# A change to a kernel

A Trainium2 kernel in Tile. Each change is traced through the code before it is run; then its result is given, and at the end why.

## The inputs

From the reference program:

~~~python
kernel_name = 'mk_gnn_resnorm_d1_gnn_160_9e9229'
def setup_inputs(seed: int = 0):
    np.random.seed(seed)
    _w = jnp.asarray
    def _rec_inputs():
        import jax
        import jax.numpy as jnp
        _gk = jax.random.key(seed)
        x = -1.686e-05 + 1 * jax.random.normal(jax.random.fold_in(_gk, 1), (50000, 160), jnp.float32)
        _s = jax.random.randint(jax.random.fold_in(_gk, 2), (800000,), 0, 50000, jnp.int32)
        _d = jax.random.randint(jax.random.fold_in(_gk, 3), (800000,), 0, 50000, jnp.int32)
        _loop = jnp.arange(50000, dtype=jnp.int32)
        src = jnp.concatenate([_s, _d, _loop])
        dst = jnp.concatenate([_d, _s, _loop])
        _o = jnp.argsort(dst, stable=True)
        src = src[_o]
        dst = dst[_o]
        edge_attr_4 = (-0.000107899 + 1.00008 * jax.random.normal(jax.random.fold_in(_gk, 11), (1650000, 4), jnp.float32))
        return x, src, dst, edge_attr_4
    x, src, dst, edge_attr_4 = _rec_inputs()
    def _L0_gnn_setup():
        import jax, jax.numpy as jnp
        import numpy as np
        N, E = (50000, 800000)
        MUL0, MUL1 = (64, 32)
        D = MUL0 + 3 * MUL1
        INV3 = float(1.0 / np.sqrt(3.0))
        INV6 = float(1.0 / np.sqrt(6.0))
        C0 = float(1.0 / np.sqrt(MUL0 + MUL1))
        C1 = float(np.sqrt(3.0 / (MUL0 + 2 * MUL1)))
        LIN_S = float(1.0 / np.sqrt(MUL0))
        LIN_V = float(1.0 / np.sqrt(MUL1))
        key = jax.random.key(seed)
        ks = jax.random.split(key, 10)
        x = jax.random.normal(ks[0], (N, D), dtype=jnp.float32)
        sh = jax.random.normal(ks[1], (E, 4), dtype=jnp.float32)
        edge_index = jax.random.randint(ks[2], (2, E), 0, N, dtype=jnp.int64)
        W1 = jax.random.normal(ks[3], (MUL0, MUL0), dtype=jnp.float32)
        W2 = jax.random.normal(ks[4], (MUL1, MUL0), dtype=jnp.float32)
        W3 = jax.random.normal(ks[5], (MUL0, MUL1), dtype=jnp.float32)
        W4 = jax.random.normal(ks[6], (MUL1, MUL1), dtype=jnp.float32)
        W5 = jax.random.normal(ks[7], (MUL1, MUL1), dtype=jnp.float32)
        Ws = jax.random.normal(ks[8], (MUL0, MUL0), dtype=jnp.float32)
        Wv = jax.random.normal(ks[9], (MUL1, MUL1), dtype=jnp.float32)
        return {'x': x, 'sh': sh, 'W1': W1, 'W2': W2, 'W3': W3, 'W4': W4, 'W5': W5, 'Ws': Ws, 'Wv': Wv, 'edge_index': edge_index}
    _L0_gnn_all = _L0_gnn_setup()
    _L0_gnn_in = {k: v for k, v in _L0_gnn_all.items() if k in ('W1', 'W2', 'W3', 'W4', 'W5', 'Ws', 'Wv', )}
    del _L0_gnn_all
    return {
        "x": x,
        "src": src,
        "dst": dst,
        "edge_attr_4": edge_attr_4,
        "L0_gnn_W1": _L0_gnn_in["W1"],
        "L0_gnn_W2": _L0_gnn_in["W2"],
        "L0_gnn_W3": _L0_gnn_in["W3"],
        "L0_gnn_W4": _L0_gnn_in["W4"],
        "L0_gnn_W5": _L0_gnn_in["W5"],
        "L0_gnn_Ws": _L0_gnn_in["Ws"],
        "L0_gnn_Wv": _L0_gnn_in["Wv"],
    }
~~~

## The kernel

This version passes the check below. Parts that the changes do not touch are left out, as marked.

~~~python
import math
from collections import deque
from contextlib import ExitStack
from functools import partial
import concourse.bass as bass
import concourse.tile as tile
from concourse import mybir
from concourse._compat import with_exitstack
from concourse.bass import ds
from concourse.masks import make_identity
F32 = mybir.dt.float32
I32 = mybir.dt.int32
BF16 = mybir.dt.bfloat16
U8 = mybir.dt.uint8
AF = mybir.ActivationFunctionType
ALU = mybir.AluOpType
AX = mybir.AxisListType
ET = mybir.EngineType
PSUM = bass.MemoryType.PSUM
LANDED = mybir.DependencyInfo(mybir.DependencyClass.Sync, mybir.DependencyReason.DATA)
P = 128
MUL0, MUL1 = 64, 32
D = MUL0 + 3 * MUL1
NK = 4
EPS = 1e-5
HALF = 0.5
# ... lines 27 to 30 left out
LIN_S = 1.0 / math.sqrt(MUL0)
LIN_V = 1.0 / math.sqrt(MUL1)
W = 32
QG = P // W
FB = P // NK
ND = D // FB
PG = 3
SG = 21
HEAD = 63
BP = 2
SB = 4
RP = 128
RS = 16
KM = 31
AHEAD = 3
SUMS = 3
def plan(n_nodes, n_edges):
    nblk = 125
    assert n_nodes % nblk == 0
    assert W == FB
    nb = n_nodes // nblk
    again = 9
    per_unit = P * n_nodes / n_edges
# ... lines 54 to 57 left out
    row = group * P + math.floor(per_unit * group * (1 - n_nodes / n_edges))
# ... lines 59 to 66 left out
def tile_gnn_resnorm(ctx: ExitStack, tc: tile.TileContext, x, src, dst, attr, W1, W2, W3, W4, W5, Ws, Wv, out, n_edges):
    nc = tc.nc
    N = x.shape[0]
    NBLK, NB, GA, G, NU, NG, L, NH, NR, FAR = plan(N, n_edges)
    EH = NH * G * P
    degree = n_edges / N
    const = ctx.enter_context(tc.tile_pool(name="const", bufs=1))
    dram = ctx.enter_context(tc.tile_pool(name="dram", bufs=1, space=bass.MemoryType.DRAM))
    ident = const.tile([P, P], F32, name="ident")
    make_identity(nc, ident)
    eps_t = const.tile([P, 1], F32, name="eps_t")
    nc.gpsimd.memset(eps_t, EPS * HALF * HALF)
    slots = const.tile([P, P], F32, name="slots")
    nc.gpsimd.iota(slots, pattern=[[1, P]], base=0, channel_multiplier=0, allow_small_or_imprecise_dtypes=True)
    BVd = dram.tile([D, NK * D], F32, name="BVd")
    BWk = const.tile([P, ND, D], F32, name="BWk")
    more = const.tile([1, 2], I32, name="more")
# ... lines 84 to 86 left out
    def weights(wp, psum):
        BS = wp.tile([MUL0, NK, D], F32, name="BS")
        BV = wp.tile([MUL1, 3, NK, D], F32, name="BV")
# ... lines 90 to 92 left out
        for name, w in (("W1", W1), ("W2", W2), ("W3", W3), ("W4", W4), ("W5", W5), ("Ws", Ws), ("Wv", Wv)):
            wsb[name] = wp.tile(list(w.shape), F32, name=name)
            nc.scalar.dma_start(wsb[name], w)
        def product(a, b):
            ra, ca = wsb[a].shape
            cb = wsb[b].shape[1]
            pt = psum.tile([ca, ra], F32, name="pt", tag="misc")
            nc.tensor.transpose(pt, wsb[a], ident[:ra, :ra])
            at = wp.tile([ca, ra], F32, name=f"{a}T")
            nc.vector.tensor_copy(at, pt)
            pp = psum.tile([ra, cb], F32, name="pp", tag="misc")
            nc.tensor.matmul(pp, at, wsb[b], start=True, stop=True)
            return pp
        def vec(rows, i):
            return rows[:, MUL0:D].rearrange("p (w i) -> p w i", i=3)[:, :, i]
# ... lines 108 to 127 left out
    def norm1(pool, ph, xt, n):
        y = pool.tile([P, D], F32, name="y")
        nc.vector.scalar_tensor_tensor(y[:n], ph, 0.0, xt, op0=ALU.max, op1=ALU.add)
        st = pool.tile([P, 6], F32, name="st")
        nc.vector.bn_stats(st[:n], y[:n])
        mv = pool.tile([P, 2], F32, name="mv")
        nc.vector.bn_aggr(mv[:n], st[:n])
        return y, mv
    def norm2(pool, mv, n):
        rstd = pool.tile([P, 1], F32, name="rstd")
        nc.scalar.activation(rstd[:n], mv[:n, 1:2], AF.Sqrt, bias=eps_t[:n])
        return rstd
    def norm3(o, y, mv, rstd, n):
        nc.vector.reciprocal(rstd[:n], rstd[:n])
        nc.vector.tensor_scalar(o[:n], y[:n], mv[:n, 0:1], rstd[:n], op0=ALU.subtract, op1=ALU.mult)
        return o
    def near(g):
        p = g * G * P
        return p / degree if p <= EH else EH / degree + (p - EH) / (degree - 1)
    nblocks = math.ceil(N / P)
    S = SB * P
# ... lines 149 to 154 left out
    NSC = math.ceil(NG / SG)
# ... lines 156 to 161 left out
    NSEG = seg_of[-1] + 1
    assert seg_of == sorted(seg_of) and set(seg_of) == set(range(NSEG)) and NSEG * S >= nblocks * P
    TW = max(h - k * S for h, k in zip(high, seg_of)) + W
    first_of = [seg_of.index(k) for k in range(NSEG)]
    last_of = [max(g for g in range(NG) if low[g] < (b + 1) * P) for b in range(nblocks)]
    with tc.tile_pool(name="once", bufs=1) as once, tc.tile_pool(name="raw", bufs=2) as rawp, \
            tc.tile_pool(name="idx", bufs=2) as idxp, tc.tile_pool(name="rows", bufs=4) as rowp, \
            tc.tile_pool(name="hots", bufs=1) as hotp, tc.tile_pool(name="ops", bufs=AHEAD + 1) as op, tc.tile_pool(name="sums", bufs=2) as sump, \
            tc.tile_pool(name="ring", bufs=2) as ringp, tc.tile_pool(name="node", bufs=6) as np_, \
            tc.tile_pool(name="ahead", bufs=6) as aheadp, \
            tc.tile_pool(name="psC", bufs=1, space=PSUM) as psC, tc.tile_pool(name="psK", bufs=1, space=PSUM) as psK, \
            tc.tile_pool(name="psP", bufs=1, space=PSUM) as psP, tc.tile_pool(name="psA", bufs=SUMS, space=PSUM) as psA, \
            tc.tile_pool(name="psM", bufs=1, space=PSUM) as psM, ExitStack() as later_pools:
        spotp, ownp = (later_pools.enter_context(tc.tile_pool(name=name, bufs=bufs))
                       for name, bufs in (("spot", 3), ("own", 2)))
        extremes = once.tile([P, 2, NSC], F32, name="extremes")
        count_ = once.tile([1, SG], F32, name="count")
        nc.gpsimd.iota(count_, pattern=[[1, SG]], base=0, channel_multiplier=0, allow_small_or_imprecise_dtypes=True)
        dev = once.tile([1, SG], F32, name="dev")
        nc.vector.memset(dev, 0.0)
        bank = psC.tile([P, 4, P], F32, name="bank")
        slotsP = bank[:, 0, :]
        nc.vector.tensor_copy(slotsP, slots)
        shareP, sumP = bank[:, 3, 64:64 + NK], bank[:, 3, 96:96 + BP * P // W]
        dq = nc.sync
        begun = []
        def load(s):
            g0 = s * SG
            ng = min(NG, g0 + SG) - g0
            u0, f0 = (g0 * G, g0) if s + 1 < NSC else ((g0 + ng) * G - P, g0 + ng - W)
            at = (g0 * G - u0, g0 - f0, ng)
            def fetch(to, what, c):
                rows = what.rearrange("(u i q) -> i u q", u=P, i=NK)
                dq.dma_start(to, rows)
            def fetch_first(to, what, c):
                firsts = what.rearrange("(g q) -> g q", g=W)[:, 0:1]
                with nc.allow_non_contiguous_dma(reason="one number of each group"):
                    dq.dma_start(to, firsts.unsqueeze(0).to_broadcast([NK, W, 1]))
            if g0 >= NH:
                C = 2 + NK
                if s * SG > NH:
                    f0 = g0 + ng - W
                    at = (at[0], g0 - f0, ng)
                p0, q0 = u0 * P - EH, f0 * G * P - EH
                r6 = rawp.tile([P, NK * W * C], F32, name="raw").rearrange("p (b e c) -> p b e c", b=NK, e=W)
                fd = rawp.tile([P, 1], F32, name="fd")
                fetch_first(fd, edges[0, q0 * C + 1:(q0 + W * G * P) * C + 1], C)
                fetch(r6.rearrange("p b e c -> p b (e c)"), edges[0, p0 * C:(p0 + P * P) * C], C)
                return s, at, None, None, fd, r6[:, :, :, 0:2].rearrange("p b e c -> p c b e"), r6[:, :, :, 2:]
            e, f = slice(u0 * P, (u0 + P) * P), slice(f0 * G * P, (f0 + W) * G * P)
            raw = rawp.tile([P, NK * W * (2 + NK)], F32, name="raw")
            ri = raw.bitcast(I32)[:, :2 * NK * W].rearrange("p (c b e) -> p c b e", c=2, b=NK)
            ra = raw[:, 2 * NK * W:].rearrange("p (b e k) -> p b e k", b=NK, e=W)
            fi = rawp.tile([P, 1], I32, name="fi")
            fetch(ri[:, 0], src1[e].rearrange("e o -> (e o)"), 1)
            fetch(ri[:, 1], dst1[e].rearrange("e o -> (e o)"), 1)
            fetch_first(fi, dst1[f].rearrange("e o -> (e o)"), 1)
            fetch(ra.rearrange("p b e k -> p b (e k)"), attr[e].rearrange("e k -> (e k)"), NK)
            return s, at, ri, fi, None, None, ra
        def cast(loaded):
            s, at, ri, fi, fd, ef, af = loaded
            if ri is not None:
                ef = rawp.tile([P, 2, NK, W], F32, name="rf")
                fd = rawp.tile([P, 1], F32, name="ff")
                if s == 0:
                    nc.vector.tensor_copy(ef[:, 0], ri[:, 0])
                nc.scalar.copy(fd, fi)
                begun.append(nc.scalar.copy(ef[:, 1:], ri[:, 1:]) if s == 0 else nc.scalar.copy(ef, ri))
            return s, at, fd, ef, af
        sources = [once.tile([P, P], I32, name=f"sources{i}") for i in range(2)]
        def clip_sources(s, n, us):
            si = sources[s % 2]
            begun.append(nc.vector.tensor_scalar(si[:, :n], bank[:, 1, us], 0.0, float(N - 1), op0=ALU.max, op1=ALU.min))
            tc.declare_no_dep(begun[-1].ins, group=f"gathered{s % 2}", reason="VectorE has turned the sums of their rows")
            return si
        def turned(a, b):
            return bank[:, 1 + a:1 + b, :].rearrange("p c (l b) -> p c b l", b=NK)
        spot_of, spots_of, ring = {}, {}, {}
        def aim(s, ng, baseB):
# ... lines 241 to 243 left out
            center = idxp.tile([1, SG], I32, name="center")
            nc.vector.tensor_scalar(center, count_, each, near(g0) + (gs.start - g0) * each, op0=ALU.mult, op1=ALU.add)
            to = idxp.tile([1, SG], F32, name="to")
            nc.vector.scalar_tensor_tensor(to[:, :ng], center[:, :ng], float(-off), baseB[0:1, :ng], op0=ALU.add, op1=ALU.max)
            nc.vector.scalar_tensor_tensor(to[:, :ng], center[:, :ng], float(off), to[:, :ng], op0=ALU.add, op1=ALU.min)
            off_ = idxp.tile([1, SG], F32, name="off_")
            nc.vector.tensor_tensor(off_[:, :ng], baseB[0:1, :ng], to[:, :ng], op=ALU.not_equal)
            nc.vector.tensor_tensor(dev[:, :ng], dev[:, :ng], off_[:, :ng], op=ALU.add)
            spot = spotp.tile([1, SG], I32, name="spot")
# ... lines 253 to 257 left out
        def find(g):
            if g not in spot_of:
                s, u = g // SG, g % SG
                n = min(math.ceil(SG / 2), SG - u, NG - g)
                _, v = nc.values_load_multi_w_load_instructions(
                    spots_of[s][0:1, u:u + n], engines=[ET.DVE], min_val=0, max_val=TW - W,
                    skip_runtime_bounds_check_because="held within bounds")
                for i in range(n):
                    k = seg_of[g + i]
                    spot_of[g + i] = nc.s_assert_within(v[i], low[g + i] - k * S, high[g + i] - k * S,
                                                        skip_runtime_bounds_check_because="held within bounds")
            return spot_of.pop(g)
        def place(cast_):
# ... lines 271 to 277 left out
            baseB = idxp.tile([P, W], F32, name="baseB")
# ... lines 279 to 286 left out
            pk = psK.tile([P, NK, P], F32, name="pk")
# ... lines 288 to 291 left out
            rel = idxp.tile([P, P], F32, name="rel")
# ... lines 293 to 299 left out
        def gather(s, placed, u, n):
            xg = rowp.tile([P, PG * G, D], F32, name="xg")
            for j in range(n):
                tc.add_to_no_dep_group(f"gathered{s % 2}", nc.gpsimd.indirect_dma_start(
                    out=xg[:, j, :], out_offset=None, in_=x,
                    in_offset=bass.IndirectOffsetOnAxis(ap=placed[0][:, u + j:u + j + 1], axis=0)).ins)
            return [xg[:, j, :] for j in range(n)]
        def spread(placed, u, n):
            si, rel, pk = placed
            hot = hotp.tile([P, PG * G, W], F32, name="hot")
            nc.vector.tensor_tensor(hot[:, :n], slotsP[:, 0:W].unsqueeze(1).to_broadcast([P, n, W]),
                                    rel[:, u:u + n].unsqueeze(2).to_broadcast([P, n, W]), op=ALU.is_equal)
            ha = op.tile([P, PG * G, NK, W], F32, name="ha")
            nc.vector.tensor_tensor(ha[:, :n], hot[:, :n].unsqueeze(2).to_broadcast([P, n, NK, W]),
                                    pk[:, :, u:u + n].rearrange("p k u -> p u k").unsqueeze(3)
                                    .to_broadcast([P, n, NK, W]), op=ALU.mult)
            return ha
        written = {"misc": [], "ps": []}
        def fresh(kind):
            written[kind].append([])
        def wrote(kind, ins):
            ws = written[kind]
            for old in ws[-1 - SUMS] if kind == "ps" and len(ws) > SUMS else []:
                tc.declare_no_dep(ins.ins, old, reason="its reader has waited for it")
            ws[-1].append(ins.ins)
            return ins
        def group_sums(p, rows, ha):
            ps = psA.tile([P, PG, D], F32, name="ps")
            fresh("ps")
            for j, xr in enumerate(rows):
                mm = nc.tensor.matmul(ps[:, j // G, :], ha[:, j].rearrange("p k w -> p (k w)"), xr,
                                      start=j % G == 0, stop=j % G == G - 1)
                if j % G == 0:
                    wrote("ps", mm)
                else:
                    written["ps"][-1].append(mm.ins)
                yield ps
        def turn_sums(p, ps):
            s, g, ng = pairs[p]
            at = sump.tile([P, PG, ND, W], F32, name="sums")
# ... lines 340 to 350 left out
        C = 2 + NK
        npacks = math.ceil(NR / RP)
        real = math.ceil((n_edges - EH) / L)
        LW = math.ceil(L / W) * W
        def row_start(r):
            lo, hi = (math.floor(r * L * (1 - 1 / degree)) - 2 * FAR - 2, math.ceil(r * L * (1 - 1 / degree)) + 2 * FAR + 2)
            return (max(lo, 0), hi if r else 0), (max(math.floor((EH + r * L) / degree) - FAR - 2, 0),
                                                  math.ceil((EH + r * L) / degree) + FAR + 2)
        edges = dram.tile([1, (row_start(NR - 1)[0][1] + L) * C], F32, name="edges")
        selves = dram.tile([1, (row_start(NR - 1)[1][1] + W) * NK], F32, name="selves")
# ... lines 361 to 363 left out
        def row_table(tmp):
            raw = tmp.tile([npacks, RP + 1], I32, name="raw")
            at = tmp.tile([npacks, RP + 1], F32, name="at")
            node = tmp.tile([npacks, RP + 1], F32, name="node")
            whole = tmp.tile([npacks, RP + 1], I32, name="whole")
# ... lines 369 to 377 left out
            zeros = tmp.tile([P, nz * NK], F32, name="zeros")
# ... lines 379 to 401 left out
        def pack(c):
# ... lines 403 to 407 left out
            def read():
                T["pri"] = pri = packp.tile([P, 2, L + 1], I32, name="pri")
                T["pra"] = pra = packp.tile([P, LW, NK], F32, name="pra")
                dq.dma_start(pri[:n, 0, :L], src1[e].rearrange("(r e) o -> r (e o)", e=L))
                dq.dma_start(pri[:n, 1, :L], dst1[e].rearrange("(r e) o -> r (e o)", e=L))
                dq.dma_start(pri[:n, 1, L:], dst1[e0 + L:e0 + L + n * L].rearrange("(r e) o -> r (e o)", e=L)[:, 0:1])
                dq.dma_start(pra[:n, :L].rearrange("r e k -> r (e k)"), attr[e].rearrange("(r e) k -> r (e k)", e=L))
            def begin():
                T["prow"] = rows = packp.tile([P, L + 1, C], F32, name="prow")
# ... lines 417 to 419 left out
                T["marks"] = psP.tile([P, 1024], F32, name="marks")
                T["cum"] = packp.tile([P, L + 1], F32, name="cum")
                T["hit"] = packp.tile([P, L], F32, name="hit")
                T["mine"] = packp.tile([P, W, NK], F32, name="mine")
# ... lines 424 to 428 left out
            def count(h, a, e):
                rows, m, cum, hit = T["prow"], T["marks"][:n], T["cum"], T["hit"][:, a:e]
                q = slice(0, e - a)
                nc.scalar.copy(m[:, q], T["pri"][:n, 0, a:e])
                nc.vector.tensor_tensor(hit[:n, q], m[:, q], rows[:n, a:e, 1], op=ALU.is_equal)
                nc.vector.tensor_tensor(m[:, q], m[:, q], rows[:n, a + 1:e + 1, 1], op=ALU.not_equal)
                nc.vector.tensor_tensor(m[:, q], m[:, q], hit[:n, q], op=ALU.mult)
                nc.vector.tensor_tensor_scan(cum[:n, a + 1:e + 1], m[:, q], limit[:n].to_broadcast([n, e - a]),
                                             cum[:n, a:a + 1], op0=ALU.add, op1=ALU.min)
            def mark(h, a, e):
                rows, m, cum, far = T["prow"], T["marks"][:n], T["cum"], T["far"]
                q = slice(0, e - a)
                nc.vector.scalar_tensor_tensor(m[:, q], cum[:n, a:e], float(KM), m[:, q], op0=ALU.is_lt, op1=ALU.mult)
                nc.vector.scalar_tensor_tensor(far[:n, a:e], m[:, q], 0.0, cum[:n, a + 1:e + 1],
                                               op0=ALU.is_equal, op1=ALU.mult)
                nc.vector.tensor_tensor(m[:, q], m[:, q], cum[:n, a + 1:e + 1], op=ALU.mult)
            def examine(h, a, e):
                rows, m, wk = T["prow"], T["marks"][:n], T["hit"][:, a:e]
                q = slice(0, e - a)
                col = slice(c, c + 1)
                nc.vector.scalar_tensor_tensor(wk[:n, q], rows[:n, a:e, 1], rows[:n, 0, 1:2], m[:, q],
                                               op0=ALU.subtract, op1=ALU.subtract)
                nc.vector.scalar_tensor_tensor(wk[:n, q], wk[:n, q], 1.0, m[:, q], op0=ALU.add, op1=ALU.mult)
                nc.vector.tensor_reduce(packed[:n, 0, col], wk[:n, q], axis=AX.X, op=ALU.min)
                nc.vector.tensor_reduce(packed[:n, 1, col], wk[:n, q], axis=AX.X, op=ALU.max)
            def aim(h, a, e):
                m, to = T["marks"][:n], T["hit"].bitcast(I32)[:n, a:e]
                q = slice(0, e - a)
                nc.vector.tensor_tensor(to, place_[:n, a:e], m[:, q], op=ALU.subtract)
                nc.vector.tensor_scalar(to, to, W - 1, W, op0=ALU.bitwise_and, op1=ALU.bitwise_or)
                nc.vector.scalar_tensor_tensor(to, m[:, q], 0.0, to, op0=ALU.is_gt, op1=ALU.mult)
            for h, (a, e_) in enumerate(halves):
                steps += [partial(f, h, a, e_) for f in (count, mark, examine, aim)]
            def close():
                rows, cum = T["prow"], T["cum"]
                nc.vector.scalar_tensor_tensor(counts[:n, 0, c:c + 1], cum[:n, L:L + 1], rows[:n, 0, 1:2], rows[:n, L, 1:2],
                                               op0=ALU.add, op1=ALU.subtract)
                f = max(0, min(n, real - 1 - r0))
                if f:
                    nc.vector.tensor_copy(counts[:f, 1, c:c + 1], cum[:f, L:L + 1])
# ... lines 469 to 487 left out
            def moves(far, what, all_):
                bits = KM.bit_length()
                for b in range(bits):
                    yield from shift(b, T[far].bitcast(I32), T[what], b == bits - 1 and not all_)
            def pick(a, e):
                m = T["marks"][:n, 0:e - a]
                nc.vector.tensor_scalar(m, T["hit"].bitcast(I32)[:n, a:e], float(W), None, op0=ALU.is_equal)
                pra = T["pra"][:n, a:e]
                nc.vector.tensor_tensor(pra, pra, m.unsqueeze(2).to_broadcast([n, e - a, NK]), op=ALU.mult)
            def collect():
                nc.vector.tensor_reduce(T["mine"][:n], T["pra"][:n].rearrange("p (m w) k -> p w k m", w=W),
                                        axis=AX.X, op=ALU.add)
# ... lines 500 to 526 left out
            def put(mem, at, what):
                size = 4 * what.shape[1] * what.shape[2]
                dq.dma_start(mem[ds(at, size)].rearrange("(o f) -> o f", o=1),
                             what.bitcast(U8).rearrange("p e c -> p (e c)"))
            def stored():
                rows_stored[0] = r0 + n
            for head, j in [(False, j) for j in range(RS)] + [(True, 0)]:
                steps.append(partial(store, head, j))
            return steps + [stored]
        def rows_of(b):
            nb = min(P, N - b * P)
            return nb, slice(b * P, b * P + nb)
        def together(b):
            bs = list(range(b // BP * BP, min(nblocks, b // BP * BP + BP)))
            return bs if all(rows_of(i)[0] == P for i in bs) else [b]
        def ahead(bs):
            nb = rows_of(bs[0])[0]
            n0, n1 = rows_of(bs[0])[1].start, rows_of(bs[-1])[1].stop
            xt = aheadp.tile([P, BP, D], F32, name="xt")
            dq.dma_start(xt[:nb, :len(bs)], x[n0:n1, :].rearrange("(h n) d -> n h d", h=len(bs)))
            mv = np_.tile([P, BP, 2], F32, name="mv")
            return [(xt, mv, h) for h in range(len(bs))]
        def begin_segment(k):
            ring[k] = ringp.tile([P, ND, TW], F32, name="ring")
            own = own_blocks(k)
            end = min((own[-1][-1] + 1) * P, nblocks * P) - k * S if own else 0
            (nc.vector if k else nc.gpsimd).memset(ring[k][:, :, end:], 0.0)
        def own_blocks(k):
            if min((k + 1) * S, N) <= row_start(0)[1][0]:
                return []
            return [list(range(b, min(b + BP, nblocks))) for b in range(k * SB, min((k + 1) * SB, nblocks), BP)]
        def ask_own(k, bs, got):
            n0, n1 = rows_of(bs[0])[1].start, rows_of(bs[-1])[1].stop
            assert rows_stored[0] == NR or row_start(rows_stored[0])[1][0] >= n1
            n = n1 - n0
            nq = next(q for q in range(math.ceil(n / W), n + 1) if n % q == 0)
            m = n // nq
            assert nq <= BP * P // W
            xr = ownp.tile([P, BP * P // W, D], F32, name="xr")
            sa = ownp.tile([P, BP * P // W, NK], F32, name="sa")
            got.extend((xr, sa, nq))
            mine = x[n0:n1, :].rearrange("(w q) d -> w (q d)", q=nq)
            shares = selves[0, n0 * NK:n1 * NK].rearrange("(w f) -> w f", w=m)
            if m == W:
                dq.dma_start(xr[:, :nq].rearrange("p q d -> p (q d)"), mine.unsqueeze(0).to_broadcast([NK, W, nq * D]))
                dq.dma_start(sa[:, :nq].rearrange("p q k -> p (q k)"),
                             shares.unsqueeze(0).to_broadcast([NK, W, nq * NK]))
                return
            nc.vector.memset(xr[:, :nq], 0.0)
            nc.vector.memset(sa[:, :nq], 0.0)
            for part in range(NK):
                r = slice(part * W, part * W + m)
                dq.dma_start(xr[r, :nq].rearrange("p q d -> p (q d)"), mine)
                dq.dma_start(sa[r, :nq].rearrange("p q k -> p (q k)"), shares)
        def set_own(k, bs, got):
            xr, sa, nq = got
            nc.vector.tensor_tensor(sa[:, :nq], sa[:, :nq], shareP.unsqueeze(1).to_broadcast([P, nq, NK]), op=ALU.mult)
            nc.vector.tensor_reduce(sumP[:, :nq], sa[:, :nq], axis=AX.X, op=ALU.add)
            nc.vector.tensor_tensor(xr[:, :nq], xr[:, :nq], sumP[:, :nq].unsqueeze(2).to_broadcast([P, nq, D]), op=ALU.mult)
            c0 = bs[0] * P - k * S
            c1 = (bs[-1] + 1) * P - k * S
            assert c0 + nq * W <= TW
            nc.vector.transpose(ring[k][:, :, c0:c0 + nq * W].rearrange("p b (w q) -> p q b w", q=nq),
                                xr[:, :nq].rearrange("p q (b f) -> p q b f", f=FB))
            if c0 + nq * W < c1:
                nc.vector.memset(ring[k][:, :, c0 + nq * W:c1], 0.0)
        products = {}
        def block(b, xt, mv, h):
            nb, row = rows_of(b)
            k, c0 = b // SB, b % SB * P
            bs = together(b)
            if b == bs[0]:
                products[b] = psM.tile([P, BP, D], F32, name="phb", tag="misc")
                fresh("misc")
            ph = products[bs[0]]
            for i in range(ND):
                wrote("misc", nc.tensor.matmul(ph[:nb, h], ring[k][:, i, c0:c0 + nb], BWk[:, i, :],
                                               start=i == 0, stop=i == ND - 1))
                yield 1
            if b != bs[-1]:
                return
            n = len(bs)
            y = xt[:nb, :n]
            nc.vector.scalar_tensor_tensor(y, ph[:nb, :n], 0.0, y, op0=ALU.max, op1=ALU.add)
            st = np_.tile([P, BP, 6], F32, name="st")
            for i in range(n):
                nc.vector.bn_stats(st[:nb, i], y[:, i])
            for i in range(n):
                nc.vector.bn_aggr(mv[:nb, i], st[:nb, i])
        pairs = [(s, g, min(PG, NG - g, (s + 1) * SG - g)) for s in range(NSC)
                 for g in range(s * SG, min(NG, (s + 1) * SG), PG)]
        ones = once.tile([P, P], F32, name="ones")
        nc.vector.memset(ones, 1.0)
# ... lines 620 to 625 left out
        for _ in placing:
            pass
        first_ones = [begun[0].ins, begun[1].ins, begun[-2].ins, begun[-1].ins]
        strayed = once.tile([P, 2], F32, name="strayed")
        nc.vector.memset(strayed, 0.0)
        spots = once.tile([npacks, 2 * RP], I32, name="spots")
        limit = once.tile([P, 1], F32, name="limit")
        nc.vector.memset(limit, float(KM))
        quarter = once.tile([P, NK], F32, name="quarter")
        of_k = once.tile([P, NK], F32, name="of_k")
        nc.gpsimd.iota(quarter, pattern=[[-W, NK]], base=0, channel_multiplier=1, allow_small_or_imprecise_dtypes=True)
        nc.vector.tensor_scalar(of_k, quarter, 0.0, None, op0=ALU.is_ge)
        nc.vector.scalar_tensor_tensor(shareP, quarter, float(W), of_k, op0=ALU.is_lt, op1=ALU.mult)
        none = once.tile([P, 1], I32, name="none")
        nc.vector.memset(none, 0)
        packed = once.tile([P, 2, npacks], F32, name="packed")
        counts = once.tile([P, 2, npacks], F32, name="counts")
# ... lines 643 to 645 left out
        place_ = once.tile([P, L], F32, name="place")
        nc.gpsimd.iota(place_, pattern=[[1, L]], base=1, channel_multiplier=0, allow_small_or_imprecise_dtypes=True)
        later = {}
        tasks, credit = deque(), [0.0]
        def after_pair(p, f, *args):
            later.setdefault(p, []).append((f, args))
        def hand_over(p):
            for f, args in later.pop(p, []):
                tasks.append((f, args))
        def work(more_):
            credit[0] = min(credit[0] + more_, more_)
            while tasks and credit[0] > 0:
                if isinstance(tasks[0], tuple):
                    f, args = tasks[0]
                    tasks[0] = f(*args) or iter(())
                cost = next(tasks[0], None)
                if cost is None:
                    tasks.popleft()
                else:
                    credit[0] -= cost
        of_nodes, rstds = {}, {}
        def do_ahead(b):
            bs = together(b)
            if b == bs[0]:
                of_nodes.update(zip(bs, ahead(bs)))
        def do_block(b):
            yield from block(b, *of_nodes[b])
        def do_root(b):
            bs = together(b)
            if b == bs[-1]:
                n, (_, mv, _) = rows_of(b)[0], of_nodes[b]
                rstds[b] = np_.tile([P, BP], F32, name="rstd")
                nc.scalar.activation(rstds[b][:n, :len(bs)], mv[:n, :len(bs), 1], AF.Sqrt, bias=eps_t[:n])
        def do_store(b):
            bs = together(b)
            if b == bs[-1]:
                n, rstd = rows_of(b)[0], rstds.pop(b)
                nc.vector.reciprocal(rstd[:n, :len(bs)], rstd[:n, :len(bs)])
                for i in bs:
                    xt, mv, h = of_nodes[i]
                    nc.vector.tensor_scalar(xt[:n, h], xt[:n, h], mv[:n, h, 0:1], rstd[:n, h:h + 1],
                                            op0=ALU.subtract, op1=ALU.mult)
        def do_send(b):
            bs = together(b)
            if b == bs[-1]:
                n0, n1 = rows_of(bs[0])[1].start, rows_of(b)[1].stop
                xt = of_nodes[b][0]
                dq.dma_start(out[n0:n1, :].rearrange("(h n) d -> n h d", h=len(bs)), xt[:rows_of(b)[0], :len(bs)])
                for i in bs:
                    of_nodes.pop(i)
        def do_cast(s):
            raws[s] = cast(raws[s])
        def do_place(s):
            yield from place(raws.pop(s))
        def flag(i, most):
            return nc.values_load(more[0:1, i:i + 1], min_val=0, max_val=most,
                                  skip_runtime_bounds_check_because="0 or the number of passes")
        def examine_all():
            checks = ((extremes[:, 0], ALU.min, 0.0, ALU.is_lt), (extremes[:, 1], ALU.max, W - 1.0, ALU.is_gt),
# ... lines 705 to 709 left out
            worst = once.tile([P, len(checks)], F32, name="worst")
            wrong = once.tile([P, len(checks)], F32, name="wrong")
# ... lines 712 to 716 left out
            bad = once.tile([P, 1], F32, name="bad")
# ... lines 718 to 722 left out
        def read_flags():
            flags.extend((flag(0, 1), flag(1, NB)))
        START = 2
        raws, has, flags = {}, {}, []
        def spread_pair(p):
            if p < len(pairs):
                s, g, ng = pairs[p]
                has[p] = spread(placed[s], (g - s * SG) * G, ng * G)
        for p in range(AHEAD):
            spread_pair(p)
        per = SG // PG
        def reach(s):
            end = min(NG, (s + 1) * SG) * G * P
            if s * SG < NH:
                return 0
            if s + 1 < NSC:
                end = max(end, (s * SG * G + P) * P)
            if s * SG == NH:
                end = max(end, (s * SG + W) * G * P)
            return end - EH
        packs, due = [], []
        for i in range(npacks):
            first = next(s for s in range(NH // SG, NSC)
                         if reach(s) > row_start(i * RP)[0][0])
            own = next((k for k in range(NSEG) if min((k + 1) * S, N) > row_start(i * RP)[1][0] and own_blocks(k)), NSEG - 1)
            due.append(min((first - 1) * per - 1, first_of[own] // PG - 5))
            packs.append(pack(i))
        done, began = 0, START
        behind_sources.close()
        for k in range(1, NSEG):
            p = first_of[k] // PG
            after_pair(max(p - 2, START), begin_segment, k)
            for bs in own_blocks(k):
                got = []
                after_pair(p - 5, ask_own, k, bs, got)
                after_pair(p - 2, set_own, k, bs, got)
        for b, g in enumerate(last_of):
            p = g // PG
            after_pair(max(p - 2, START - 1), do_ahead, b)
            for d, f in ((1, do_block), (2, do_root), (3, do_store), (4, do_send)):
                after_pair(p + d, f, b)
        later_pools.enter_context(tc.manual_schedule(engines={ET.SP, ET.PE, ET.DVE, ET.Activation}))
        turning = None
        for p, (s, g, ng) in enumerate(pairs):
            if p % per == 0 and s + 1 < NSC:
                end = reach(s + 1)
                assert end <= 0 or rows_stored[0] == NR or end <= row_start(rows_stored[0])[0][0]
                raws[s + 1] = load(s + 1)
                after_pair(p + 1, do_cast, s + 1)
                if s + 2 == NSC:
                    after_pair(p + 4, examine_all)
                    after_pair(p + 6, read_flags)
            rows = gather(s, placed[s], (g - s * SG) * G, ng * G)
            for j, ps in enumerate(group_sums(p, rows, has.pop(p))):
                if j == 1 and turning:
                    turn_sums(*turning)
                    turning = None
                if j == 3:
                    spread_pair(p + AHEAD)
                    if (p + AHEAD) % per == per - 1 and s + 1 < NSC:
                        for _ in do_place(s + 1):
                            pass
                work(1.0)
                if packs and p >= START:
                    when = p + (j + 1) / (ng * G)
                    todo = math.ceil(len(packs[0]) * min(1, (when - began) / max(1, due[0] - began)))
# ... lines 789 to 796 left out
            if p == START - 2:
                with ExitStack() as behind, tc.tile_pool(name="begin", bufs=1) as beginp:
# ... lines 799 to 801 left out
            if p == START - 1:
                with ExitStack() as behind, tc.tile_pool(name="table", bufs=1) as tablep:
# ... lines 804 to 806 left out
                packp = later_pools.enter_context(tc.tile_pool(name="pack", bufs=1))
# ... lines 808 to 813 left out
    JU = NU // P
    mm_d = dram.tile([2, NU], F32, name="mm_d")
    tab_d = dram.tile([2, NB], I32, name="tab_d")
    tab = const.tile([1, 2, NB], I32, name="tab")
    CB = math.ceil(NB / P)
    while NB % CB:
        CB += 1
    PB = NB // CB
    SEG = JU * max(s for s in range(1, 17) if P % s == 0)
    once_more, blocks = flags
    general = ctx.enter_context(tc.tile_pool(name="general", bufs=1))
    base = general.tile([P, NB], F32, name="base")
    BWh = general.tile([D // 2, 2, NK, D], F32, name="BWh")
    with tc.tile_pool(name="up", bufs=1) as up, tc.tile_pool(name="us", bufs=2) as us, tc.For_i(0, once_more, 1):
        nc.scalar.dma_start(BWh.rearrange("p h k o -> p h (k o)"), BVd.rearrange("(h p) o -> p h o", h=2))
        nc.gpsimd.iota(base, pattern=[[NBLK, NB]], base=0, channel_multiplier=0, allow_small_or_imprecise_dtypes=True)
        dall = up.tile([P, JU, P], I32, name="dall")
        mm = up.tile([P, 2, JU], F32, name="mm")
# ... lines 832 to 835 left out
        lob = up.tile([PB, CB], F32, name="lob")
        hib = up.tile([PB, CB], F32, name="hib")
# ... lines 838 to 842 left out
        far = up.tile([PB, 2, CB, nseg], F32, name="far2")
        for s in range(nseg):
            seg = us.tile([PB, 2, SEG], F32, name="seg")
            nc.sync.dma_start(seg, mm_d[:, s * SEG:(s + 1) * SEG].unsqueeze(0).to_broadcast([PB, 2, SEG]))
            num = us.tile([PB, 2, SEG], F32, name="num")
# ... lines 848 to 851 left out
            for c in range(CB):
                hit = us.tile([PB, SEG], F32, name="hit")
                nc.vector.tensor_scalar(hit, seg[:, 1], lob[:, c:c + 1], None, op0=ALU.is_ge)
                nc.vector.scalar_tensor_tensor(hit, seg[:, 0], hib[:, c:c + 1], hit, op0=ALU.is_lt, op1=ALU.mult)
                at = us.tile([PB, 2, SEG], F32, name="at")
                nc.vector.tensor_mul(at, num, hit.unsqueeze(1).to_broadcast([PB, 2, SEG]))
                nc.vector.tensor_reduce(far[:, :, c, s], at, axis=AX.X, op=ALU.max)
        ends = up.tile([PB, 2, CB], F32, name="ends")
        nc.vector.tensor_reduce(ends, far, axis=AX.X, op=ALU.max)
        f = up.tile([PB, CB], F32, name="f")
        nc.vector.tensor_scalar(f, ends[:, 0], -1.0, float(NU), op0=ALU.mult, op1=ALU.add)
        nc.vector.tensor_tensor(f, f, ends[:, 1], op=ALU.min)
        ti = up.tile([PB, 2, CB], I32, name="ti")
# ... lines 865 to 867 left out
        nc.sync.dma_start(tab, tab_d.unsqueeze(0))
    def table(row, b):
        return nc.values_load(tab[0:1, row, ds(b, 1)], engines=mybir.ALL_ENGINES, min_val=0, max_val=NU - GA + 1,
                              skip_runtime_bounds_check_because="computed here, as a number of units")
    with tc.tile_pool(name="edges2", bufs=2) as ep, tc.tile_pool(name="ops2", bufs=2) as op, \
            tc.tile_pool(name="node2", bufs=1) as np_, tc.tile_pool(name="psA2", bufs=2, space=PSUM) as psA, \
            tc.tile_pool(name="psF2", bufs=1, space=PSUM) as psF:
        with tc.For_i(0, blocks, 1) as b:
            u0 = table(0, b)
            u1 = table(1, b)
            acc = np_.tile([NBLK, NK, D], F32, name="acc")
            nc.vector.memset(acc, 0.0)
            with tc.For_i(u0, u1, GA) as u:
                u = nc.s_assert_within(u, 0, NU - GA, skip_runtime_bounds_check_because="below u1")
                s_t = ep.tile([P, GA], I32, name="s_t")
                d_t = ep.tile([P, GA], I32, name="d_t")
                a_t = ep.tile([P, GA, NK], F32, name="a_t")
# ... lines 885 to 888 left out
                rel = ep.tile([P, GA], F32, name="rel2")
                nc.vector.tensor_scalar(rel, d_t, base[:, ds(b, 1)], None, op0=ALU.subtract)
                xg = op.tile([P, GA, D], F32, name="xg2")
# ... lines 892 to 895 left out
                hot = op.tile([P, GA, NBLK], F32, name="hotb")
                nc.vector.tensor_tensor(hot, slots[:, :NBLK].unsqueeze(1).to_broadcast([P, GA, NBLK]),
                                        rel.unsqueeze(2).to_broadcast([P, GA, NBLK]), op=ALU.is_equal)
                xa = op.tile([P, GA, NK, D], F32, name="xa")
                nc.vector.tensor_mul(xa, xg.unsqueeze(2).to_broadcast([P, GA, NK, D]),
                                     a_t.unsqueeze(3).to_broadcast([P, GA, NK, D]))
                ps = psA.tile([NBLK, 2, 512], F32, name="ps2")
# ... lines 903 to 909 left out
            for h in range(2):
                pt = psF.tile([D // 2, NK, P], F32, name="pt2")
                for k in range(NK):
                    nc.tensor.transpose(pt[:, k, :NBLK], acc[:, k, h * (D // 2):(h + 1) * (D // 2)], ident[:NBLK, :NBLK])
                at = np_.tile([D // 2, NK, NBLK], F32, name=f"ac{h}")
                nc.scalar.copy(at, pt[:, :, :NBLK])
                parts.append(at)
            ph = psF.tile([NBLK, D], F32, name="ph2")
# ... lines 918 to 923 left out
            xt = np_.tile([NBLK, D], F32, name="xt2")
            nc.scalar.dma_start(xt, x[row, :])
            y, mv = norm1(np_, ph, xt, NBLK)
            o = np_.tile([P, D], F32, name="o")
            norm3(o, y, mv, norm2(np_, mv, NBLK), NBLK)
            nc.scalar.dma_start(out[row, :], o[:NBLK])
_WEIGHTS = ["L0_gnn_W1", "L0_gnn_W2", "L0_gnn_W3", "L0_gnn_W4", "L0_gnn_W5", "L0_gnn_Ws", "L0_gnn_Wv"]
def kernel(**inputs):
# ... lines 932 to 947 left out
    args = [nc.dram_tensor(name, a.shape, mybir.dt.from_np(a.dtype), kind="ExternalInput").ap()
            for name, a in arrays.items()]
    out = nc.dram_tensor("out_0", x.shape, F32, kind="ExternalOutput").ap()
# ... lines 951 to 955 left out
~~~

## The check

Each version is built for the chip and then run in the instruction-level simulator with its race detector on. The run must end, and the outputs must be finite and agree with the reference within bounds. A version can fail by a data race, a semaphore race, a deadlock, NaN or inf, wrong values, a read of memory that it has not written, or a refusal by the build. The simulator fills memory that was never written with NaN and refuses most reads of bytes that still belong to an earlier tile. Tile gives a tile its slot at its first write; tiles of one tag take their slots in the order in which the code first writes them, while other ready work may be reordered; a deadlock over slots is found when the kernel is built.

## Change 1, to the kernel above

~~~diff
--- before.py
+++ after.py
@@ -37,7 +37,9 @@
 PG = 3
 SG = 21
 HEAD = 63
-BP = 2
+BP = 4
+AT = 2
+REST = 8
 SB = 4
 RP = 128
 RS = 16
@@ -168,12 +170,12 @@
             tc.tile_pool(name="idx", bufs=2) as idxp, tc.tile_pool(name="rows", bufs=4) as rowp, \
             tc.tile_pool(name="hots", bufs=1) as hotp, tc.tile_pool(name="ops", bufs=AHEAD + 1) as op, tc.tile_pool(name="sums", bufs=2) as sump, \
             tc.tile_pool(name="ring", bufs=2) as ringp, tc.tile_pool(name="node", bufs=6) as np_, \
-            tc.tile_pool(name="ahead", bufs=6) as aheadp, \
+            tc.tile_pool(name="ahead", bufs=3) as aheadp, \
             tc.tile_pool(name="psC", bufs=1, space=PSUM) as psC, tc.tile_pool(name="psK", bufs=1, space=PSUM) as psK, \
             tc.tile_pool(name="psP", bufs=1, space=PSUM) as psP, tc.tile_pool(name="psA", bufs=SUMS, space=PSUM) as psA, \
             tc.tile_pool(name="psM", bufs=1, space=PSUM) as psM, ExitStack() as later_pools:
         spotp, ownp = (later_pools.enter_context(tc.tile_pool(name=name, bufs=bufs))
-                       for name, bufs in (("spot", 3), ("own", 2)))
+                       for name, bufs in (("spot", 3), ("own", 1)))
         extremes = once.tile([P, 2, NSC], F32, name="extremes")
         count_ = once.tile([1, SG], F32, name="count")
         nc.gpsimd.iota(count_, pattern=[[1, SG]], base=0, channel_multiplier=0, allow_small_or_imprecise_dtypes=True)
@@ -182,7 +184,7 @@
         bank = psC.tile([P, 4, P], F32, name="bank")
         slotsP = bank[:, 0, :]
         nc.vector.tensor_copy(slotsP, slots)
-        shareP, sumP = bank[:, 3, 64:64 + NK], bank[:, 3, 96:96 + BP * P // W]
+        shareP, sumP = bank[:, 3, 64:64 + NK], bank[:, 3, 96:96 + SB * P // W]
         dq = nc.sync
         begun = []
         def load(s):
@@ -538,14 +540,14 @@
             return nb, slice(b * P, b * P + nb)
         def together(b):
             bs = list(range(b // BP * BP, min(nblocks, b // BP * BP + BP)))
-            return bs if all(rows_of(i)[0] == P for i in bs) else [b]
+            return [i for i in bs if (rows_of(i)[0] == P) == (rows_of(b)[0] == P)]
         def ahead(bs):
             nb = rows_of(bs[0])[0]
             n0, n1 = rows_of(bs[0])[1].start, rows_of(bs[-1])[1].stop
             xt = aheadp.tile([P, BP, D], F32, name="xt")
-            dq.dma_start(xt[:nb, :len(bs)], x[n0:n1, :].rearrange("(h n) d -> n h d", h=len(bs)))
+            dq.dma_start(xt[:nb, :len(bs)], x[n0:n1, :].rearrange("(n h) d -> n h d", h=len(bs)))
             mv = np_.tile([P, BP, 2], F32, name="mv")
-            return [(xt, mv, h) for h in range(len(bs))]
+            return xt, mv
         def begin_segment(k):
             ring[k] = ringp.tile([P, ND, TW], F32, name="ring")
             own = own_blocks(k)
@@ -554,16 +556,16 @@
         def own_blocks(k):
             if min((k + 1) * S, N) <= row_start(0)[1][0]:
                 return []
-            return [list(range(b, min(b + BP, nblocks))) for b in range(k * SB, min((k + 1) * SB, nblocks), BP)]
+            return [list(range(k * SB, min((k + 1) * SB, nblocks)))]
         def ask_own(k, bs, got):
             n0, n1 = rows_of(bs[0])[1].start, rows_of(bs[-1])[1].stop
             assert rows_stored[0] == NR or row_start(rows_stored[0])[1][0] >= n1
             n = n1 - n0
             nq = next(q for q in range(math.ceil(n / W), n + 1) if n % q == 0)
             m = n // nq
-            assert nq <= BP * P // W
-            xr = ownp.tile([P, BP * P // W, D], F32, name="xr")
-            sa = ownp.tile([P, BP * P // W, NK], F32, name="sa")
+            assert nq <= SB * P // W
+            xr = ownp.tile([P, SB * P // W, D], F32, name="xr")
+            sa = ownp.tile([P, SB * P // W, NK], F32, name="sa")
             got.extend((xr, sa, nq))
             mine = x[n0:n1, :].rearrange("(w q) d -> w (q d)", q=nq)
             shares = selves[0, n0 * NK:n1 * NK].rearrange("(w f) -> w f", w=m)
@@ -590,29 +592,28 @@
                                 xr[:, :nq].rearrange("p q (b f) -> p q b f", f=FB))
             if c0 + nq * W < c1:
                 nc.vector.memset(ring[k][:, :, c0 + nq * W:c1], 0.0)
-        products = {}
-        def block(b, xt, mv, h):
-            nb, row = rows_of(b)
-            k, c0 = b // SB, b % SB * P
-            bs = together(b)
-            if b == bs[0]:
-                products[b] = psM.tile([P, BP, D], F32, name="phb", tag="misc")
+        def block(bs, xt, mv):
+            nb = rows_of(bs[0])[0]
+            n, k, c0 = len(bs), bs[0] // SB, bs[0] % SB * P
+            assert n == 1 or c0 + n * nb <= S
+            st = np_.tile([P, BP, 6], F32, name="st")
+            for h0 in range(0, n, AT):
+                hs = range(h0, min(n, h0 + AT))
+                ph = psM.tile([P, AT, D], F32, name="phb", tag="misc")
                 fresh("misc")
-            ph = products[bs[0]]
-            for i in range(ND):
-                wrote("misc", nc.tensor.matmul(ph[:nb, h], ring[k][:, i, c0:c0 + nb], BWk[:, i, :],
-                                               start=i == 0, stop=i == ND - 1))
-                yield 1
-            if b != bs[-1]:
-                return
-            n = len(bs)
-            y = xt[:nb, :n]
-            nc.vector.scalar_tensor_tensor(y, ph[:nb, :n], 0.0, y, op0=ALU.max, op1=ALU.add)
-            st = np_.tile([P, BP, 6], F32, name="st")
-            for i in range(n):
-                nc.vector.bn_stats(st[:nb, i], y[:, i])
-            for i in range(n):
-                nc.vector.bn_aggr(mv[:nb, i], st[:nb, i])
+                for h in hs:
+                    for i in range(ND):
+                        nodes = ring[k][:, i, c0:c0 + n * nb].rearrange("p (c h) -> p h c", h=n)[:, h]
+                        wrote("misc", nc.tensor.matmul(ph[:nb, h - h0], nodes, BWk[:, i, :], start=i == 0, stop=i == ND - 1))
+                        yield 1
+                y = xt[:nb, hs.start:hs.stop]
+                nc.vector.scalar_tensor_tensor(y, ph[:nb, :len(hs)], 0.0, y, op0=ALU.max, op1=ALU.add)
+                for h in hs:
+                    nc.vector.bn_stats(st[:nb, h], xt[:nb, h])
+                for h in hs:
+                    nc.vector.bn_aggr(mv[:nb, h], st[:nb, h])
+                for _ in range(REST if hs.stop < n else 0):
+                    yield 1
         pairs = [(s, g, min(PG, NG - g, (s + 1) * SG - g)) for s in range(NSC)
                  for g in range(s * SG, min(NG, (s + 1) * SG), PG)]
         ones = once.tile([P, P], F32, name="ones")
@@ -664,35 +665,24 @@
                 else:
                     credit[0] -= cost
         of_nodes, rstds = {}, {}
-        def do_ahead(b):
-            bs = together(b)
-            if b == bs[0]:
-                of_nodes.update(zip(bs, ahead(bs)))
-        def do_block(b):
-            yield from block(b, *of_nodes[b])
-        def do_root(b):
-            bs = together(b)
-            if b == bs[-1]:
-                n, (_, mv, _) = rows_of(b)[0], of_nodes[b]
-                rstds[b] = np_.tile([P, BP], F32, name="rstd")
-                nc.scalar.activation(rstds[b][:n, :len(bs)], mv[:n, :len(bs), 1], AF.Sqrt, bias=eps_t[:n])
-        def do_store(b):
-            bs = together(b)
-            if b == bs[-1]:
-                n, rstd = rows_of(b)[0], rstds.pop(b)
-                nc.vector.reciprocal(rstd[:n, :len(bs)], rstd[:n, :len(bs)])
-                for i in bs:
-                    xt, mv, h = of_nodes[i]
-                    nc.vector.tensor_scalar(xt[:n, h], xt[:n, h], mv[:n, h, 0:1], rstd[:n, h:h + 1],
-                                            op0=ALU.subtract, op1=ALU.mult)
-        def do_send(b):
-            bs = together(b)
-            if b == bs[-1]:
-                n0, n1 = rows_of(bs[0])[1].start, rows_of(b)[1].stop
-                xt = of_nodes[b][0]
-                dq.dma_start(out[n0:n1, :].rearrange("(h n) d -> n h d", h=len(bs)), xt[:rows_of(b)[0], :len(bs)])
-                for i in bs:
-                    of_nodes.pop(i)
+        def do_ahead(bs):
+            of_nodes[bs[0]] = ahead(bs)
+        def do_block(bs):
+            yield from block(bs, *of_nodes[bs[0]])
+        def do_root(bs):
+            n, (_, mv) = rows_of(bs[0])[0], of_nodes[bs[0]]
+            rstds[bs[0]] = np_.tile([P, BP], F32, name="rstd")
+            nc.scalar.activation(rstds[bs[0]][:n, :len(bs)], mv[:n, :len(bs), 1], AF.Sqrt, bias=eps_t[:n])
+        def do_store(bs):
+            n, rstd, (xt, mv) = rows_of(bs[0])[0], rstds.pop(bs[0]), of_nodes[bs[0]]
+            nc.vector.reciprocal(rstd[:n, :len(bs)], rstd[:n, :len(bs)])
+            for h in range(len(bs)):
+                nc.vector.tensor_scalar(xt[:n, h], xt[:n, h], mv[:n, h, 0:1], rstd[:n, h:h + 1],
+                                        op0=ALU.subtract, op1=ALU.mult)
+        def do_send(bs):
+            n0, n1 = rows_of(bs[0])[1].start, rows_of(bs[-1])[1].stop
+            xt, _ = of_nodes.pop(bs[0])
+            dq.dma_start(out[n0:n1, :].rearrange("(n h) d -> n h d", h=len(bs)), xt[:rows_of(bs[0])[0], :len(bs)])
         def do_cast(s):
             raws[s] = cast(raws[s])
         def do_place(s):
@@ -757,10 +747,11 @@
                 after_pair(p - 5, ask_own, k, bs, got)
                 after_pair(p - 2, set_own, k, bs, got)
         for b, g in enumerate(last_of):
-            p = g // PG
-            after_pair(max(p - 2, START - 1), do_ahead, b)
-            for d, f in ((1, do_block), (2, do_root), (3, do_store), (4, do_send)):
-                after_pair(p + d, f, b)
+            bs, p = together(b), g // PG
+            if b == bs[-1]:
+                after_pair(max(p - 2, START - 1), do_ahead, bs)
+                for d, f in ((1, do_block), (3, do_root), (4, do_store), (5, do_send)):
+                    after_pair(p + d, f, bs)
         later_pools.enter_context(tc.manual_schedule(engines={ET.SP, ET.PE, ET.DVE, ET.Activation}))
         turning = None
         for p, (s, g, ng) in enumerate(pairs):
@@ -768,10 +759,11 @@
                 end = reach(s + 1)
                 assert end <= 0 or rows_stored[0] == NR or end <= row_start(rows_stored[0])[0][0]
                 raws[s + 1] = load(s + 1)
-                after_pair(p + 1, do_cast, s + 1)
                 if s + 2 == NSC:
                     after_pair(p + 4, examine_all)
                     after_pair(p + 6, read_flags)
+            if p % per == 2 and s + 1 < NSC:
+                do_cast(s + 1)
             rows = gather(s, placed[s], (g - s * SG) * G, ng * G)
             for j, ps in enumerate(group_sums(p, rows, has.pop(p))):
                 if j == 1 and turning:
~~~

### Trace

1. The hunks in order.
 - Constants: `BP` goes from 2 to 4; `AT = 2` and `REST = 8` are new.
 - Pools: `ahead` goes from 6 to 3 bufs, `own` from 2 to 1.
 - `sumP` widens to `bank[:, 3, 96:112]`.
 - `together` returns blocks of equal fullness. `ahead` reads x as `(n h) d` and returns `xt, mv`.
 - `own_blocks` gives one list per segment. `ask_own` tiles are `SB * P // W` = 16 wide.
 - `block` handles a whole list, two PSUM tiles of tag `misc` in turn, with strided `ring` columns.
 - The `do_*` functions take `bs` and key `of_nodes` by `bs[0]`.
 - Scheduling is once per list, with root, store and send one pair later.
 - `do_cast` leaves the queue for a direct call at `p % per == 2`.

2. Block lists. N = 50000 gives `nblocks` = 391; block 390 has 80 rows. `together(0)` to `together(3)` give [0,1,2,3]; `together(387)` gives [384..387]. `together(388)` keeps the full ones, [388,389]; `together(390)` gives [390]. The test `b == bs[-1]` fires at 3, 7, ..., 387, 389, 390, so each block is handled once, and `of_nodes[bs[0]]` is written by `do_ahead` before the other steps use it.

3. Does the row order agree between x, ring and out? `xt[n, h]` holds node n0 + n*len + h. The stationary operand is `ring[k][:, i, c0:c0 + n * nb].rearrange("p (c h) -> p h c", h=n)[:, h]`, columns h, h+4, ..., h+508. Output partition c is thus node c*4 + h, the same as xt. `do_send` uses `(n h) d` too. For [388,389], n = 2, c0 = 0, 256 columns, step 2. For [390], n = 1, c0 = 2*128 = 256, columns 256 to 335, and the assert takes `n == 1`. The three maps agree. The operand takes its partitions from dim 0 and steps along the free dim, a legal form.

4. PSUM. `ph` is [P, 2, 160] fp32, 1280 B, one bank. Could the `start` for h = 1 spoil h = 0? The Trainium skill's PSUM page says a first matmul clears bits and not data over the bank. The five matmuls for h - h0 = 0 are finished as a group before the next group begins, so no open sum is lost.

5. Second `ph` with one slot. For h0 = 2 the first matmul must wait for `nc.vector.scalar_tensor_tensor(y, ph[:nb, :len(hs)], ...)` of h0 = 0. That read is written earlier in the code, and `wrote("misc", ...)` declares no independence, because its list of old writers is taken only for `kind == "ps"`. Tile therefore keeps the release wait. For `ph` VectorE waits only on earlier matmuls, so no cycle between the two arises. The STT has one PSUM input, and SBUF for the other input and the output.

6. Written before read: `st[:nb, h]` is written for every h before `bn_aggr`; `mv` for h = 0..3 before `do_root` reads `mv[:n, :len(bs), 1]`; `rstd[:n, :len(bs)]` before the reciprocal. Unused slots of xt in [388,389] and [390] are not read.

7. Does `ahead` with 3 slots stall? SG*G within 128 units suggests G = 6: a group is 768 edges, about 23.3 nodes, a pair about 70, and 512 nodes take about 7.3 pairs. A tile lives from p-2 to p+5. The fourth list asks at about p+20, after the send. The deque is FIFO, so the send of the old tile stands earlier on the SP queue. At the tail [384..387], [388,389] and [390] need exactly three, and [380..383] was sent before.

8. Ring lifetime. Blocks 0 and 1 of a segment are now read as late as blocks 2 and 3 were. A list costs 20 + 8 = 28 credits against about 18 per pair, so it ends roughly two pairs after it is handed over. `begin_segment(k+2)` comes about five pairs after the end of segment k and follows it in the FIFO. `ringp` has two slots, and the reads precede the new memset in program order.

9. `own` with one slot. `ask_own(k)` is at p-5, `set_own(k)` at p-2, and `ask_own(k+1)` at about p+2. The reader is queued before the next writer. The assert on `rows_stored` uses n1 at the segment end, the bound the second old list already met at the same pair.

10. Shapes in `ask_own`. A full segment has n = 512, nq = 16, m = 32: the broadcast path. The last segment has n = 50000 - 49664 = 336: 11 does not divide it, 12 does, so m = 28. Then `memset` zeroes xr and sa, and four DMAs fill rows 0-27 of each part. `set_own` writes columns 0 to 384; c1 = 3*128 = 384, so no gap memset is needed. `begin_segment` has `end` = 384 and zeroes the rest. Partition rows 28-31 become zeros in columns 336 to 383. Every column read has a writer.

11. `sumP` grows to columns 96-111 of row 3; `shareP` ends at 68, and `turned` as printed indexes from row 1. Do other row-3 users reach 104-111? Parts of place and aim are left out, so this is not decided; the printed users do not overlap.

12. Cast. `load(s + 1)` runs at p % 7 = 0, the direct cast at 2, `do_place(s + 1)` at p % 7 = 3, j = 3. Every s with `s + 1 < NSC` has seven pairs, so `raws[s + 1]` exists and is cast first. The old queued call ran around the start of that same pair. ScalarE waits on DMAs issued earlier.

13. Space. `ahead`: 6*2*640 = 7680 B against 3*4*640 = 7680. `own`: xr 10240 both ways, sa 256 both ways. `node` grows by a few hundred bytes at most, and the total cannot be formed.

14. Tail. Sends for the last blocks are filed at p+5, one past the old last key. The lines after the pair loop that drain `later` are left out, so whether a fixed range limits them cannot be settled here.

15. Weighing: the printed lines show consistent node order, FIFO releases, full writes and legal operands. The riskiest new access is the strided read of `ring[k]` together with the reuse of the single `misc` slot; the `(n h) d` rearranges close the first and the earlier `scalar_tensor_tensor` read closes the second. The residual risk lies in the unseen drain and row 3 of `bank`. The forecast is a pass.

Verdict before the run: it passes the check (chance of passing: 83 in 100).

### Result

The version passed the check. It also gave the right result on a Trainium2 chip.

## Why change 1 passed

A near version deadlocked:

~~~text
DeadlockException: Deadlock detected!
Tile xt_85308 (needed by I-85309, InstDMACopy from kernel.py::548) is waiting for a slot of tag 'xt' (without tag= or offset=, a tile's tag is its name) of pool 'ahead' (bufs=3); all of that tag's slots are held by xt_84840, xt_85058, xt_85291.
If the tiles on a line above must be live at the same time, raise bufs= for their tag or give some of them another tag.
  line 943, in kernel: with tile.TileContext(nc) as tc:
~~~

From that version to this one:

~~~diff
--- before.py
+++ after.py
@@ -541,5 +541,5 @@
         def together(b):
             bs = list(range(b // BP * BP, min(nblocks, b // BP * BP + BP)))
-            return bs if all(rows_of(i)[0] == P for i in bs) else [b]
+            return [i for i in bs if (rows_of(i)[0] == P) == (rows_of(b)[0] == P)]
         def ahead(bs):
             nb = rows_of(bs[0])[0]
~~~

The change could most easily have broken on the three `xt` slots of `ahead`. A slot is held from the load in `ahead` (filed at p-2) to the send in `do_send` (p+5), and SP is in `manual_schedule`, so its DMAs keep the written order.

There are 391 blocks, so the last group is [388, 389, 390], and block 390 has only 80 rows. The near version's `return bs if all(rows_of(i)[0] == P for i in bs) else [b]` splits it into [388], [389] and [390]. With [384..387] that makes four tiles.

Taking G = 6 (not printed; about 70 nodes per pair), call the pair of block 383 zero. Block 387 then ends near 7, 388 near 9, 389 near 11 and 390 near 12. The four loads come near 5, 7, 9 and 10, but the first send only near 12. The fourth load precedes, on the same queue, the send that frees a slot.

The message names that state: xt_85308 waits while xt_84840, xt_85058 and xt_85291 hold all three slots. That these are the four tail lists is likely; the message prints no block numbers.

The new `together` keeps [388, 389] as one list, so the tail needs three tiles. The deciding rule is in the message: tiles live at the same time must fit in `bufs`.

The trace in hindsight. The forecast was right. Step 7 decided it: "[384..387], [388,389] and [390] need exactly three", with the earlier send before them. It rested on a guess, "suggests G = 6", since plan is left out. Step 15 ranked the strided read and the `misc` slot as riskiest; the near run shows the `xt` slots as the place that failed. Two details are off and change nothing in the forecast. Step 10 counts four DMAs, but the loop over `part` issues eight, four into `xr` and four into `sa`. Step 8 understates how late the ring is read: the old code read each block after its own last pair, while each strided operand now takes columns of all four blocks, so all of them are read until the end of the list. The pass settles, for the simulator, the doubts of steps 11 and 14: row 3 of `bank`, and the left-out drain of `later`, which now has to reach p+5. It also settles the space total that step 13 could not form. The right result on a chip was reported separately.

To carry over. When blocks are grouped and a pool's bufs are cut to match, count the tiles live at the ragged tail, from load to send on a fixed-order queue, and not only in the steady state.
